# A change to a kernel

A Trainium2 kernel in Tile. Each change is traced through the code before it is run; then its result is given, and at the end why.

## The inputs

From the reference program:

~~~python
kernel_name = 'mk_metaformer_d2_conv_nchw128_67af74'
~~~

The reference program's inputs, by name, type and shape:

~~~text
x: float32 [4, 128, 128, 128]
L0_conv_w_off: float32 [18, 128, 3, 3]
L0_conv_w_conv: float32 [128, 128, 3, 3]
L0_ffn_router_w: float32 [128, 8]
L0_ffn_router_b: float32 [8]
L0_ffn_expert_w: float32 [8, 128, 128]
L0_ffn_expert_b: float32 [8, 128]
L1_conv_alphas: float32 [128, 128]
L1_conv_betas: float32 [128, 128]
L1_ffn_gate_w: float32 [64, 128]
L1_ffn_gate_b: float32 [64]
L1_ffn_weight1: float32 [64, 129, 512]
L1_ffn_weight2: float32 [64, 513, 128]
~~~

## The kernel

This version passes the check below. Parts that the changes do not touch are left out, as marked.

~~~python
from contextlib import ExitStack
import concourse.bass as bass
import concourse.tile as tile
from concourse import mybir
from concourse.masks import make_identity
from concourse._compat import with_exitstack
F32 = mybir.dt.float32
I32 = mybir.dt.int32
U32 = mybir.dt.uint32
AF = mybir.ActivationFunctionType
ALU = mybir.AluOpType
AX = mybir.AxisListType
PSUM = bass.MemoryType.PSUM
DRAM = bass.MemoryType.DRAM
P = 128
NB = 4
NTOK = P * P
E0 = 8
E1 = 64
HID = 512
NJ = HID // P
TOPK = 8
TAPS = 9
EPS_C = 1e-6
EPS_T = 1e-5
RB = 8
# ... lines 27 to 37 stand in the diff
    def __getattr__(self, name):
        issue = getattr(self.engine, name)
        def issued(*args, **kwargs):
            return self.tc.keep_in_program_order(issue(*args, **kwargs))
        return issued
class Engines:
    def __init__(self, tc):
        nc = tc.nc
# ... lines 46 to 51 stand in the diff
        y, z = 1 + 2 * g, 126 - 2 * g
        groups.append(([y, y + 1, z, z + 1], [3, 2, 1, 0], [(0, y, 2), (2, z, 2)]))
    groups.append(([63, 64, 65, 0], [2, 1, 0, 3], [(0, 63, 3), (3, 0, 1)]))
    return groups
@with_exitstack
def metaformer_kernel(
    ctx: ExitStack,
    tc: tile.TileContext,
    x: bass.AP,
    w_off: bass.AP,
    w_conv: bass.AP,
    router_w: bass.AP,
    router_b: bass.AP,
    expert_w: bass.AP,
    expert_b: bass.AP,
    alphas: bass.AP,
    gate_w: bass.AP,
    gate_b: bass.AP,
    weight1: bass.AP,
    weight2: bass.AP,
    out: bass.AP,
):
    nc = tc.nc
    out_cm = out.rearrange("b c h w -> b c (h w)")
    const = ctx.enter_context(tc.tile_pool(name="const", bufs=1))
    dram = ctx.enter_context(tc.tile_pool(name="dram", bufs=1, space=DRAM))
    ident = const.tile([P, P], F32, name="ident")
    make_identity(nc, ident)
    eps_c = const.tile([P, 1], F32, name="eps_c")
    nc.vector.memset(eps_c, EPS_C)
    eps_t = const.tile([P, 1], F32, name="eps_t")
    nc.vector.memset(eps_t, EPS_T)
    x2_d = dram.tile([NB * NTOK, P], F32, name="x2_d")
    log_d = [dram.tile([2 * E1, NTOK], F32, name=f"log_d{p}") for p in range(NB // 2)]
    def rstd_of(pool, mv, n, eps, tag):
        r = pool.tile([P, n], F32, name=f"{tag}_rs", tag=f"{tag}_rs")
        nc.scalar.activation(r, mv[:, :, 1], AF.Sqrt, bias=eps)
        nc.vector.reciprocal(r, r)
        return r
    def layernorm(pool, src, dst, n, eps, tag):
        st = pool.tile([P, n, 6], F32, name=f"{tag}_st", tag=f"{tag}_st")
        mv = pool.tile([P, n, 2], F32, name=f"{tag}_mv", tag=f"{tag}_mv")
        for i in range(n):
            nc.vector.bn_stats(st[:, i, :], src(i))
            nc.vector.bn_aggr(mv[:, i, :], st[:, i, :])
        r = rstd_of(pool, mv, n, eps, tag)
        nb = pool.tile([P, n], F32, name=f"{tag}_nb", tag=f"{tag}_nb")
        nc.vector.scalar_tensor_tensor(nb, mv[:, :, 0], -1.0, r, ALU.mult, ALU.mult)
        for i in range(n):
            nc.scalar.activation(
                dst(i), src(i), AF.Identity, bias=nb[:, i : i + 1], scale=r[:, i : i + 1]
            )
    with ExitStack() as main:
        wts = main.enter_context(tc.tile_pool(name="wts", bufs=1))
# ... lines 106 to 120 stand in the diff
                self.table = tabs.tile([TW * TC, 2 * P], F32, name=f"table{b}", tag="table")
# ... lines 122 to 131 stand in the diff
                    out=self.xc[t], in_=x[self.b, :, t * RB : (t + 1) * RB, :]
                )
            def border(self):
                eng.sync.dma_start(
                    out=self.grid[0:P, 0 : TC : TC - 1, :],
                    in_=zeros.rearrange("p (j e) -> p j e", j=2),
                )
                eng.sync.dma_start(
                    out=self.grid[P:TW, 0 : TC : TC - 1, :],
                    in_=zeros[0:1].rearrange("p (j e) -> p j e", j=2),
                )
        first = Image(0)
        first.load(0)
        first.load(1)
        woff_sb = wts.tile([P, TAPS, 32], F32, name="woff_sb")
        nc.vector.memset(woff_sb, 0.0)
        nc.sync.dma_start(out=woff_sb[:, :, 0 : 2 * TAPS], in_=w_off)
        wconv_sb = wts.tile([P, TAPS, P], F32, name="wconv_sb")
        nc.sync.dma_start(out=wconv_sb, in_=w_conv)
        rw_sb = wts.tile([P, E0], F32, name="rw_sb")
        nc.sync.dma_start(out=rw_sb, in_=router_w)
        rb_bc = wts.tile([P, E0], F32, name="rb_bc")
        nc.sync.dma_start(out=rb_bc, in_=router_b.unsqueeze(0).to_broadcast([P, E0]))
        ew_sb = wts.tile([P, E0, P], F32, name="ew_sb")
        nc.sync.dma_start(out=ew_sb, in_=expert_w.rearrange("e d c -> d e c"))
        eb_sb = wts.tile([4 * E0, 4, P], F32, name="eb_sb")
        nc.vector.memset(eb_sb, 0.0)
        for s in range(4):
            nc.sync.dma_start(out=eb_sb[s * E0 : (s + 1) * E0, s, :], in_=expert_b)
# ... lines 161 to 167 left out
        nc.sync.dma_start(out=gb_sb, in_=gate_b.unsqueeze(1))
        flip = wts.tile([P, P], F32, name="flip")
        nc.gpsimd.memset(flip, 0.0)
        for base in (0, -P):
            nc.gpsimd.affine_select(
                out=flip,
                in_=flip,
                compare_op=ALU.not_equal,
                fill=1.0,
                base=base,
                pattern=[[1, P]],
                channel_multiplier=1,
            )
        by_i = wts.tile([P, CB, 3, 3], I32, name="by_i")
        nc.gpsimd.iota(by_i, pattern=[[1, CB], [1, 3], [0, 3]], base=0, channel_multiplier=0)
        by = wts.tile([P, CB, TAPS], F32, name="by")
        nc.vector.tensor_copy(by, by_i.rearrange("p y a b -> p y (a b)"))
        bx_i = wts.tile([P, 3, 3], I32, name="bx_i")
        nc.gpsimd.iota(bx_i, pattern=[[0, 3], [1, 3]], base=0, channel_multiplier=1)
        bx = wts.tile([P, TAPS], F32, name="bx")
        nc.vector.tensor_copy(bx, bx_i.rearrange("p a b -> p (a b)"))
        e_i = wts.tile([P, E0], I32, name="e_i")
        nc.gpsimd.iota(e_i, pattern=[[1, E0]], base=0, channel_multiplier=0)
        e_f = wts.tile([P, E0], F32, name="e_f")
        nc.vector.tensor_copy(e_f, e_i)
        def stats_tile(pool, n, tag):
            return pool.tile([P, n, 2], F32, name=f"{tag}_mv", tag=f"{tag}_mv")
        def stats(pool, src, mv, tag):
            st = pool.tile([P, 6], F32, name=f"{tag}_st", tag=f"{tag}_st")
            eng.vector.bn_stats(st, src)
            eng.vector.bn_aggr(mv, st)
# ... lines 199 to 205 stand in the diff
            return r, nb
        def normalise(src, dst, n, rn):
            r, nb = rn
            for i in range(n):
                eng.scalar.activation(
                    dst(i), src(i), AF.Identity, bias=nb[:, i : i + 1], scale=r[:, i : i + 1]
                )
        def transposes(src, n, by=None):
            tr = bank([P, n, P], "tr")
            for i in range(n):
                if by is None:
                    eng.tensor.transpose(tr[:, i, :], src(i), ident)
                else:
                    eng.tensor.matmul(
# ... lines 220 to 226 stand in the diff
            if t == 0:
                eng.vector.memset(xp[:, 0:2, :], 0.0)
                eng.vector.memset(ent[:, 0, :], 0.0)
            if last:
                eng.vector.memset(xp[:, 2:3, :], 0.0)
                eng.vector.memset(ent[:, 1, :], 0.0)
            else:
                eng.vector.memset(xp[:, 2:, 0 : P + 2 : P + 1], 0.0)
                if t == 0 and 0 not in im.xc:
                    im.load(0)
# ... lines 237 to 274 stand in the diff
            )
# ... lines 276 to 304 stand in the diff
            for a, z in ((y0, cut), (cut, y1)):
                if z > a:
                    c = a // CB
                    if c not in im.off:
                        im.off[c] = pa.tile(
                            [P, CB, 2 * TAPS], F32, name=f"off{im.b}_{c}", tag="off"
                        )
                    i = a - (i0 - 1)
                    eng.vector.tensor_copy(
# ... lines 314 to 321 stand in the diff
            up = pt.tile([P, CB, TAPS], F32, name=f"up{which}", tag="up")
            w = pt.tile([P, 2, CB, TAPS], F32, name=f"w{which}", tag=f"w{which}")
# ... lines 324 to 337 stand in the diff
            off = im.off.pop(q).rearrange("p y (k d) -> p y k d", d=2)
            py = pt.tile([P, CB, TAPS], F32, name="py", tag="py")
            eng.vector.scalar_tensor_tensor(
                py, by, float(q * CB), off[:, :, :, 0], ALU.add, ALU.add
            )
            px = pt.tile([P, CB, TAPS], F32, name="px", tag="px")
# ... lines 344 to 350 stand in the diff
            eng.vector.tensor_copy(im.index[:, rows, :], xlo)
            im.weight[q] = pw.tile(
                [P, CB, TAPS, 4], F32, name=f"weight{im.b}_{q}", tag="weight", bufs=3 * P // CB // 2
# ... lines 354 to 378 stand in the diff
                self.rows, self.minus, self.runs = rows, minus, runs
            def begin(self):
# ... lines 381 to 437 stand in the diff
                            stop=(v == 3),
# ... lines 439 to 480 stand in the diff
            i8 = pb.tile([P, 4, E0], U32, name="i8", tag="i8")
            for s in range(4):
                eng.vector.max(out=m8[:, s, :], in_=lg[:, s, :])
# ... lines 484 to 498 stand in the diff
                oh.rearrange("p s j e -> p (s j) e"),
                e_f.unsqueeze(1).to_broadcast([P, 8, E0]),
# ... lines 501 to 506 stand in the diff
                share.rearrange("p s j -> p (s j)").unsqueeze(2).to_broadcast([P, 8, E0]),
                ALU.mult,
# ... lines 509 to 541 stand in the diff
                        pe[:, e, :],
                        gate[:, s, 4 * h + e : 4 * h + e + 1],
                        x1[:, s, :],
# ... lines 545 to 598 stand in the diff
                    out=log_d[b // 2][h : h + E1, y * P : (y + n) * P],
                    in_=lq[:, s : s + n, :].rearrange("p s c -> p (s c)"),
# ... lines 601 to 670 stand in the diff
    inv_sum = []
    poolT = keep.tile([P, E1, NB], F32, name="poolT")
    with ExitStack() as top:
        big = top.enter_context(tc.tile_pool(name="big", bufs=1))
        sm = top.enter_context(tc.tile_pool(name="sm", bufs=1))
        p_k = top.enter_context(tc.tile_pool(name="p_k", bufs=2, space=PSUM))
        for p in range(NB // 2):
            lo = keep.tile([P, NTOK], F32, name=f"chosen{p}")
            for h in range(4):
                c = slice(h * NTOK // 4, (h + 1) * NTOK // 4)
                nc.sync.dma_start(out=lo[:, c], in_=log_d[p][:, c])
            m8 = sm.tile([P, TOPK], F32, name="km8", tag="km8")
            nc.vector.max(out=m8, in_=lo)
            i8 = sm.tile([P, TOPK], U32, name="ki8", tag="ki8")
            nc.vector.max_index(out=i8, in_max=m8, in_values=lo)
            rest = big.tile([P, NTOK], F32, name="rest", tag="rest")
            nc.vector.match_replace(
                out=rest, in_to_replace=m8, in_values=lo, imm_value=LOWEST
            )
            nc.vector.tensor_tensor(rest, rest, lo, ALU.not_equal)
            nmax = sm.tile([P, 1], F32, name="nmax", tag="nmax")
            nc.vector.tensor_scalar(nmax, m8[:, 0:1], -1.0, None, ALU.mult)
            tot = sm.tile([P, 1], F32, name="tot", tag="tot")
            nc.scalar.activation(lo, lo, AF.Exp, bias=nmax, accum_out=tot)
            nc.vector.tensor_tensor(lo, lo, rest, ALU.mult)
            inv = keep.tile([P, 1], F32, name=f"inv{p}")
            nc.vector.reciprocal(inv, tot)
            chosen.append(lo)
            inv_sum.append(inv)
            val = sm.tile([P, TOPK], F32, name="val", tag="val")
            nc.scalar.activation(val, m8, AF.Exp, bias=nmax)
            nc.vector.tensor_scalar(val, val, inv, None, ALU.mult)
            base = sm.tile([P, 1], F32, name="base", tag="base")
            for h in range(2):
                nc.vector.memset(base[h * E1 : (h + 1) * E1], float((2 * p + h) * NTOK))
            fi = sm.tile([P, TOPK], F32, name="fi", tag="fi")
            nc.vector.tensor_copy(fi, i8)
            nc.vector.tensor_scalar(fi, fi, base, None, ALU.add)
# ... lines 709 to 711 left out
            for k in range(TOPK):
                nc.gpsimd.indirect_dma_start(
                    out=tok[:, k, :],
                    out_offset=None,
                    in_=x2_d,
                    in_offset=bass.IndirectOffsetOnAxis(ap=gi[:, k : k + 1], axis=0),
                )
            layernorm(sm, lambda i: tok[:, i, :], lambda i: tok[:, i, :], TOPK, eps_t, "k")
            nc.vector.tensor_tensor(
                tok, tok, val.unsqueeze(2).to_broadcast([P, TOPK, P]), ALU.mult
            )
            pooled = sm.tile([P, P], F32, name="pooled", tag="pooled")
            nc.vector.tensor_reduce(pooled, tok.rearrange("p k c -> p c k"), AX.X, ALU.add)
            pk = p_k.tile([P, 2, E1], F32, name="pk", tag="pk")
            nc.tensor.transpose(pk.rearrange("p b e -> p (b e)"), pooled, ident)
            nc.scalar.copy(
                poolT[:, :, 2 * p : 2 * p + 2], pk.rearrange("p b e -> p e b")
            )
    outT = keep.tile([P, NB, E1], F32, name="outT")
    with ExitStack() as ffn:
        wp = ffn.enter_context(tc.tile_pool(name="wp", bufs=2))
        fp = ffn.enter_context(tc.tile_pool(name="fp", bufs=1))
        p_h = ffn.enter_context(tc.tile_pool(name="p_h", bufs=2, space=PSUM))
        p_o = ffn.enter_context(tc.tile_pool(name="p_o", bufs=1, space=PSUM))
        p_b = ffn.enter_context(tc.tile_pool(name="p_b", bufs=2, space=PSUM))
# ... lines 737 to 741 left out
        for j in range(NJ):
            pbt = p_b.tile([P, E1], F32, name="pbt", tag="pbt")
            nc.tensor.transpose(pbt, b1[:, j * P : (j + 1) * P], ident[:E1, :E1])
# ... lines 745 to 747 left out
        nc.tensor.transpose(pbt, b2, ident[:E1, :E1])
        nc.vector.tensor_copy(b2T, pbt)
        EC = 4
        po = p_o.tile([P, E1, NB], F32, name="po2", tag="po2")
        for c in range(E1 // EC):
            ce = slice(c * EC, (c + 1) * EC)
# ... lines 754 to 761 left out
            ph = p_h.tile([P, EC, NJ, NB], F32, name="ph", tag="ph")
# ... lines 763 to 771 left out
            hb = wp.tile([P, EC * NJ, NB], F32, name="hb", tag="hb")
            nc.vector.tensor_tensor(
# ... lines 774 to 777 left out
                .unsqueeze(2)
                .to_broadcast([P, EC * NJ, NB]),
                ALU.add,
            )
            nc.scalar.activation(hb, hb, AF.Gelu)
            for e in range(EC):
                for j in range(NJ):
                    nc.tensor.matmul(
                        po[:, c * EC + e, :],
# ... lines 787 to 791 left out
        nc.vector.tensor_tensor(
            outT.rearrange("p b e -> p e b"),
            po,
            b2T.unsqueeze(2).to_broadcast([P, E1, NB]),
            ALU.add,
        )
    with ExitStack() as fin:
        fi = fin.enter_context(tc.tile_pool(name="fin", bufs=3))
        fo = fin.enter_context(tc.tile_pool(name="fo", bufs=1))
        p_f = fin.enter_context(tc.tile_pool(name="p_f", bufs=4, space=PSUM))
        for p in range(NB // 2):
            px = p_f.tile([P, P], F32, name="px2", tag="pf")
            nc.tensor.transpose(
                px, outT[:, 2 * p : 2 * p + 2, :].rearrange("p b e -> p (b e)"), ident
            )
            for h in range(2):
# ... lines 808 to 810 left out
                part = slice(h * E1, (h + 1) * E1)
                nc.vector.tensor_scalar(
                    mine[part], px[part], inv_sum[p][part], None, ALU.mult
                )
                for t in range(P // RB):
                    xt = fi.tile([P, RB, P], F32, name="xt", tag="xt")
                    r0 = b * NTOK + t * RB * P
                    nc.sync.dma_start(
                        out=xt,
                        in_=x2_d[r0 : r0 + RB * P, :].rearrange("(y x) c -> x y c", x=P),
                    )
                    ob = fi.tile([P, RB, P], F32, name="ob", tag="ob")
                    for g in range(RB // 4):
                        c0 = (t * RB + 4 * g) * P
# ... lines 825 to 832 left out
                        for i in range(4):
                            nc.tensor.matmul(
                                pf[:, i, :],
                                lhsT=xt[:, 4 * g + i, :],
                                rhs=ident,
# ... lines 838 to 842 left out
                        else:
                            nc.scalar.copy(ob[:, 4 * g : 4 * g + 4, :], pf)
                    nc.scalar.dma_start(
                        out=out_cm[b, :, t * RB * P : (t + 1) * RB * P],
                        in_=ob.rearrange("p y x -> p (y x)"),
                    )
def kernel(**inputs):
    import numpy as np
    import concourse.bacc as bacc
    from concourse.bass_utils import run_bass_kernel_spmd
    w_off = inputs["L0_conv_w_off"].transpose(1, 2, 3, 0).reshape(P, TAPS, 2 * TAPS)
    w_conv = inputs["L0_conv_w_conv"].transpose(1, 2, 3, 0).reshape(P, TAPS, P)
# ... lines 855 to 870 left out
    for name, a in given.items():
        a = np.ascontiguousarray(a)
        arrays[f"in_{name}"] = a
        args.append(
            nc.dram_tensor(
                f"in_{name}", a.shape, mybir.dt.from_np(a.dtype), kind="ExternalInput"
            ).ap()
        )
    args.append(nc.dram_tensor("out_0", (NB, P, P, P), F32, kind="ExternalOutput").ap())
# ... lines 880 to 883 left out
~~~

## The check

Each version is built for the chip and then run in the instruction-level simulator with its race detector on. The run must end, and the outputs must be finite and agree with the reference within bounds. A version can fail by a data race, a semaphore race, a deadlock, NaN or inf, wrong values, a read of memory that it has not written, or a refusal by the build. The simulator fills memory that was never written with NaN and refuses most reads of bytes that still belong to an earlier tile. Tile gives a tile its slot at its first write; tiles of one tag take their slots in the order in which the code first writes them, while other ready work may be reordered; a deadlock over slots is found when the kernel is built.

## Change 1, to the kernel above

~~~diff
--- before.py
+++ after.py
@@ -27,11 +27,12 @@
 CB = 16
 TW = P + 1
 TC = P + 2
-SPARE = 12
+AHEAD = 9
+FILLS = 3
+BLOCK = 56
 LOWEST = -3.0e38
-HALFWAY = "halfway"
+FILL = "fill"
 DONE = "done"
-PIECES = 229
 class InOrder:
     def __init__(self, tc, engine):
         self.tc, self.engine = tc, engine
@@ -46,6 +47,32 @@
         self.tensor, self.vector = InOrder(tc, nc.tensor), InOrder(tc, nc.vector)
         self.scalar, self.gpsimd = InOrder(tc, nc.scalar), InOrder(tc, nc.gpsimd)
         self.sync = InOrder(tc, nc.sync)
+class Turns:
+    def __init__(self):
+        self.slot = 0
+        self.hop = 1
+        self.jobs = []
+    def start(self, job):
+        self.jobs.append([job, self.slot, False])
+    def resume(self, one):
+        what = next(one[0], DONE)
+        if what is DONE:
+            self.jobs.remove(one)
+            return False
+        one[2] = what is FILL
+        one[1] = self.slot + (0 if one[2] else what)
+        return True
+    def steps(self):
+        for one in self.jobs[:]:
+            while one[1] <= self.slot and not one[2]:
+                if not self.resume(one):
+                    break
+    def fills(self, room):
+        for one in self.jobs[:]:
+            while one[2] and room > 0:
+                room -= 1
+                if not self.resume(one):
+                    break
 def row_groups():
     groups = []
     for g in range(31):
@@ -106,15 +133,17 @@
         pa = main.enter_context(tc.tile_pool(name="pa", bufs=2))
         pt = main.enter_context(tc.tile_pool(name="pt", bufs=1))
         pw = main.enter_context(tc.tile_pool(name="pw", bufs=2))
-        pg = main.enter_context(tc.tile_pool(name="pg", bufs=3))
+        pg = main.enter_context(tc.tile_pool(name="pg", bufs=AHEAD))
         pb = main.enter_context(tc.tile_pool(name="pb", bufs=2))
-        p_x = main.enter_context(tc.tile_pool(name="p_x", bufs=4, space=PSUM))
-        p_t = main.enter_context(tc.tile_pool(name="p_t", bufs=3, space=PSUM))
-        p_cv = main.enter_context(tc.tile_pool(name="p_cv", bufs=1, space=PSUM))
+        p_x = main.enter_context(tc.tile_pool(name="p_x", bufs=2 * FILLS, space=PSUM))
+        p_s = main.enter_context(tc.tile_pool(name="p_s", bufs=1, space=PSUM))
         tabs = main.enter_context(tc.tile_pool(name="tabs", bufs=2, space=DRAM))
         def bank(shape, name):
             return p_x.tile(shape, F32, name=name, tag="bank")
         eng = Engines(tc)
+        turns = Turns()
+        sums = p_s.tile([P, 4, P], F32, name="sums")
+        small = p_s.tile([P, 4 * P], F32, name="small")
         class Image:
             def __init__(self, b):
                 self.b = b
@@ -122,10 +151,12 @@
                 self.grid = self.table.rearrange("(i j) e -> i j e", j=TC)
                 self.index = pw.tile([P, P, TAPS], I32, name=f"index{b}", tag="index")
                 self.weight = {}
-                self.xp = None
-                self.ent = None
                 self.off = {}
                 self.xc = {}
+                self.tails = {}
+                self.normed = 0
+                self.continued = 0
+                self.done = 0
             def load(self, t):
                 self.xc[t] = pa.tile([P, RB, P], F32, name="xc", tag="xc")
                 eng.sync.dma_start(
@@ -199,7 +230,7 @@
         def scales(pool, mv, n, eps, tag):
             r = pool.tile([P, n], F32, name=f"{tag}_rs", tag=f"{tag}_rs")
             eng.scalar.activation(r, mv[:, :, 1], AF.Sqrt, bias=eps)
-            yield
+            yield 1
             eng.vector.reciprocal(r, r)
             nb = pool.tile([P, n], F32, name=f"{tag}_nb", tag=f"{tag}_nb")
             eng.vector.scalar_tensor_tensor(nb, mv[:, :, 0], -1.0, r, ALU.mult, ALU.mult)
@@ -220,7 +251,9 @@
                         tr[:, i, :], lhsT=src(i), rhs=by, is_transpose=True, start=True, stop=True
                     )
             return tr
-        def block(im, t, together):
+        def block(im, t):
+            while im.done < t - 1 or im.continued < t - 1:
+                yield 1
             last = t == P // RB
             xp = pa.tile([P, RB + 2, P + 2], F32, name=f"xp{im.b}_{t}", tag="xp")
             ent = pa.tile([P, RB + 1, P], F32, name=f"ent{im.b}_{t}", tag="ent")
@@ -237,38 +270,48 @@
                 xc = im.xc.pop(t)
                 if (t + 1) * RB < P and t + 1 not in im.xc:
                     im.load(t + 1)
+            im.tails[t] = (ent[:, RB, :], xp[:, RB : RB + 2, :])
+            halves = []
             def half(h):
+                yield FILL
                 tr = transposes(lambda i: xc[:, 4 * h + i, :], 4)
-                yield
+                yield turns.hop
+                raw = pa.tile([P, 4, P], F32, name="raw", tag="raw")
+                eng.scalar.copy(raw, tr)
+                yield 1
                 mv = stats_tile(pa, 4, "a")
                 for i in range(4):
-                    stats(pa, tr[:, i, :], mv[:, i, :], "a")
+                    stats(pa, raw[:, i, :], mv[:, i, :], "a")
+                    if i == 1 and turns.hop > 1:
+                        yield 1
+                yield 1
                 rn = yield from scales(pa, mv, 4, eps_c, "a")
-                yield
-                normalise(lambda i: tr[:, i, :], lambda i: ent[:, 1 + 4 * h + i, :], 4, rn)
-                yield
+                yield 1
+                normalise(lambda i: raw[:, i, :], lambda i: ent[:, 1 + 4 * h + i, :], 4, rn)
+                yield 1
+                yield FILL
                 tr = transposes(lambda i: ent[:, 1 + 4 * h + i, :], 4)
-                yield
+                yield turns.hop
                 eng.scalar.copy(xp[:, 2 + 4 * h : 6 + 4 * h, 1 : P + 1], tr)
+                halves.append(h)
             if not last:
-                yield
-                if together:
-                    pair = [half(0), half(1)]
-                    while pair:
-                        pair = [one for one in pair if next(one, DONE) is not DONE]
-                        if pair:
-                            yield
-                else:
-                    yield from half(0)
-                    yield from half(1)
+                yield 1
+                turns.start(half(0))
+                yield turns.hop
+                turns.start(half(1))
+            while im.normed < t:
+                yield 1
             if t > 0:
-                eng.scalar.copy(ent[:, 0, :], im.ent)
-                eng.scalar.copy(xp[:, 0:2, :], im.xp[:, RB : RB + 2, :])
-            im.xp = xp
+                before = im.tails.pop(t - 1)
+                eng.scalar.copy(ent[:, 0, :], before[0])
+                eng.scalar.copy(xp[:, 0:2, :], before[1])
+                im.continued = t
+            while not last and len(halves) < 2:
+                yield 1
+            im.normed = t + 1
             n = 1 if last else RB
             i0 = t * RB
-            im.ent = ent[:, RB, :]
-            yield
+            yield 1
             pairs = ent[:, 0:2, :].rearrange("p i c -> p (i c)").unsqueeze(1)
             pairs = bass.AP(
                 pairs.tensor, pairs.offset, [pairs.ap[0], [P, n], [1, 2 * P]]
@@ -276,29 +319,32 @@
             eng.sync.dma_start(
                 out=im.grid[i0 : i0 + n, 1 : P + 1, :].rearrange("i x e -> x i e"), in_=pairs
             )
-            yield HALFWAY
+            while im.done < t:
+                yield 1
             m = 1 if last else 2
-            po = bank([P, 2, P], "po")
-            for k in range(TAPS):
-                for j in range(1 if last else 4):
-                    y = j + k // 3
-                    eng.tensor.matmul(
-                        po[32 * j : 32 * j + 32, 0:m, :],
-                        lhsT=woff_sb[:, k, :],
-                        rhs=xp[:, y : y + 4 * m - 3 : 4, k % 3 : k % 3 + P],
-                        start=(k == 0),
-                        stop=(k == TAPS - 1),
-                    )
-                if k % 3 == 2:
-                    yield
             q = 32 if last else P
             os = pa.tile([P, 2, P], F32, name="os", tag="os")
-            eng.scalar.copy(os[0:q, 0:m, :], po[0:q, 0:m, :])
-            yield
+            for i in range(m):
+                po = small[:, 2 * P : 3 * P]
+                for k in range(TAPS):
+                    for j in range(1 if last else 4):
+                        y = j + k // 3 + 4 * i
+                        eng.tensor.matmul(
+                            po[32 * j : 32 * j + 32, :],
+                            lhsT=woff_sb[:, k, :],
+                            rhs=xp[:, y, k % 3 : k % 3 + P],
+                            start=(k == 0),
+                            stop=(k == TAPS - 1),
+                        )
+                yield turns.hop
+                eng.scalar.copy(os[0:q, i, :], po[0:q, :])
+            im.done = t + 1
+            yield 1
+            yield FILL
             tr = bank([P, 2, P], "tr")
             for i in range(m):
                 eng.tensor.transpose(tr[:, i, 0:q], os[0:q, i, :], ident[0:q, 0:q])
-            yield
+            yield turns.hop
             o = tr.rearrange("p i (j o) -> p (i j) o", o=32)
             y0, y1 = max(i0 - 1, 0), i0 - 1 + n
             cut = min(y1, (y0 // CB + 1) * CB)
@@ -314,8 +360,9 @@
                         im.off[c][:, a % CB : a % CB + z - a, :], o[:, i : i + z - a, 0 : 2 * TAPS]
                     )
             if y1 % CB == 0 or (y0 // CB) != (y1 - 1) // CB:
-                yield
+                yield 1
                 yield from positions(im, y0 // CB)
+            im.left -= 1
         def axis_of(pos, which):
             lo = pt.tile([P, CB, TAPS], F32, name=f"lo{which}", tag=f"lo{which}")
             li = pt.tile([P, CB, TAPS], I32, name=f"li{which}", tag="li")
@@ -324,14 +371,14 @@
             eng.vector.tensor_scalar(pos, pos, 0.0, float(TW), ALU.max, ALU.min)
             eng.vector.tensor_copy(li, pos)
             eng.vector.tensor_copy(lo, li)
-            yield
+            yield 1
             eng.vector.tensor_tensor(up, lo, pos, ALU.is_gt)
             eng.vector.tensor_tensor(lo, lo, up, ALU.subtract)
             eng.vector.tensor_scalar(lo, lo, float(TW - 1), None, ALU.min)
-            yield
+            yield 1
             eng.vector.tensor_tensor(w[:, 1], pos, lo, ALU.subtract)
             eng.vector.tensor_scalar(w[:, 0], w[:, 1], -1.0, 1.0, ALU.mult, ALU.add)
-            yield
+            yield 1
             return lo, w
         def positions(im, q):
             rows = slice(q * CB, (q + 1) * CB)
@@ -344,7 +391,7 @@
             eng.vector.tensor_tensor(
                 px, off[:, :, :, 1], bx.unsqueeze(1).to_broadcast([P, CB, TAPS]), ALU.add
             )
-            yield
+            yield 1
             ylo, wy = yield from axis_of(py, "y")
             xlo, wx = yield from axis_of(px, "x")
             eng.vector.scalar_tensor_tensor(xlo, ylo, float(TC), xlo, ALU.mult, ALU.add)
@@ -354,25 +401,17 @@
             )
             for s in range(4):
                 if s % 2 == 0:
-                    yield
+                    yield 1
                 eng.vector.tensor_tensor(
                     im.weight[q][:, :, :, s], wy[:, s % 2], wx[:, s // 2], ALU.mult
                 )
-        def table_of(im, together):
-            under_way = []
+        def table_of(im, pitch):
+            base = turns.slot
+            im.left = P // RB + 1
             for t in range(P // RB + 1):
-                under_way.append(block(im, t, together))
-                halfway = False
-                while not halfway:
-                    for one in list(under_way):
-                        try:
-                            halfway = next(one) == HALFWAY or halfway
-                        except StopIteration:
-                            under_way.remove(one)
-                    yield
-            for one in under_way:
-                for _ in one:
-                    yield
+                while turns.slot < base + int(t * pitch):
+                    yield 1
+                turns.start(block(im, t))
         class Group:
             def __init__(self, im, rows, minus, runs):
                 self.im, self.b = im, im.b
@@ -381,57 +420,63 @@
                 self.xg = pb.tile([P, 4, P], F32, name="xg", tag="xg")
                 for s, y, n in self.runs:
                     eng.sync.dma_start(out=self.xg[:, s : s + n, :], in_=x[self.b, :, y : y + n, :])
-            def sums(self):
-                self.pc = p_cv.tile([P, 4, P], F32, name="pc", tag="pc")
-                self.x1 = pb.tile([P, 4, P], F32, name="x1", tag="x1", bufs=6)
-                self.mv = stats_tile(pb, 4, "b")
+            def pair(self, h):
+                yield turns.hop
+                if h == 0:
+                    self.x1 = pb.tile([P, 4, P], F32, name="x1", tag="x1", bufs=7)
+                    self.mv = stats_tile(pb, 4, "b")
+                eng.scalar.copy(self.x1[:, 2 * h : 2 * h + 2, :], sums[:, 2 * h : 2 * h + 2, :])
+                for s in (2 * h, 2 * h + 1):
+                    yield 1
+                    stats(pb, self.x1[:, s, :], self.mv[:, s, :], "b")
+                if h == 1:
+                    yield 1
+                    turns.start(mixed(self))
         class Row:
             def __init__(self, group, s):
                 self.group, self.s = group, s
                 self.y = group.rows[s]
-            def gather(self):
-                self.g = pg.tile([P, TAPS, 4, P], F32, name="g", tag="g")
-                for k in range(TAPS):
-                    eng.gpsimd.indirect_dma_start(
-                        out=self.g[:, k].rearrange("p s c -> p (s c)"),
-                        out_offset=None,
-                        in_=self.group.im.table,
-                        in_offset=bass.IndirectOffsetOnAxis(
-                            ap=self.group.im.index[:, self.y, k : k + 1], axis=0
-                        ),
-                    )
+            def weights(self):
+                self.w = small[:, 4 * TAPS * self.s : 4 * TAPS * (self.s + 1)]
+                w = self.group.im.weight[self.y // CB]
+                eng.scalar.copy(self.w, w[:, self.y % CB].rearrange("p k s -> p (k s)"))
         class Chunk:
             def __init__(self, row, k0):
                 self.row, self.k0 = row, k0
                 self.shared = k0 > 0
-            def weights(self):
-                self.tr = p_t.tile([P, 4, P], F32, name="trg", tag="trg")
-                w, y = self.row.group.im.weight[self.row.y // CB], self.row.y
+            def gather(self):
+                self.g = pg.tile([P, 3, 4, P], F32, name="g", tag="g")
+                for i in range(3):
+                    k = self.k0 + i
+                    eng.gpsimd.indirect_dma_start(
+                        out=self.g[:, i].rearrange("p s c -> p (s c)"),
+                        out_offset=None,
+                        in_=self.row.group.im.table,
+                        in_offset=bass.IndirectOffsetOnAxis(
+                            ap=self.row.group.im.index[:, self.row.y, k : k + 1], axis=0
+                        ),
+                    )
+            def weighted(self):
                 n = 2 if self.shared else 3
-                self.w = self.tr[:, 3, 0 : 4 * n]
-                eng.scalar.copy(
-                    self.w,
-                    w[:, y % CB, self.k0 : self.k0 + n, :].rearrange("p k s -> p (k s)"),
-                )
-            def weighted(self):
-                k = slice(self.k0, self.k0 + (2 if self.shared else 3))
-                gf = self.row.g[:, k].rearrange("p k s c -> p (k s) c")
+                gf = self.g[:, 0:n].rearrange("p k s c -> p (k s) c")
+                w = self.row.w[:, 4 * self.k0 : 4 * (self.k0 + n)]
                 eng.vector.tensor_tensor(
-                    gf, gf, self.w.unsqueeze(2).to_broadcast(list(gf.shape)), ALU.mult
+                    gf, gf, w.unsqueeze(2).to_broadcast(list(gf.shape)), ALU.mult
                 )
             def weighted_too(self):
-                g, y = self.row.g[:, self.k0 + 2], self.row.y
+                g, y = self.g[:, 2], self.row.y
                 w = self.row.group.im.weight[y // CB]
                 for v in range(4):
                     eng.scalar.activation(
                         g[:, v, :], g[:, v, :], AF.Copy, scale=w[:, y % CB, self.k0 + 2, v : v + 1]
                     )
             def summed(self):
+                self.tr = bank([P, 3, P], "trg")
                 for i in range(3):
                     for v in range(4):
                         eng.tensor.matmul(
                             self.tr[:, i, :],
-                            lhsT=self.row.g[:, self.k0 + i, v, :],
+                            lhsT=self.g[:, i, v, :],
                             rhs=ident,
                             is_transpose=True,
                             start=(v == 0),
@@ -439,42 +484,44 @@
                         )
             def moved(self):
                 self.sT = pb.tile([P, 3, P], F32, name="sT", tag="sT", bufs=3)
-                eng.scalar.copy(self.sT, self.tr[:, 0:3, :])
+                eng.scalar.copy(self.sT, self.tr)
             def convolved(self):
                 group, s = self.row.group, self.row.s
-                pc = group.pc[:, s, :]
                 if self.k0 == 0:
-                    eng.tensor.matmul(pc, lhsT=group.xg[:, s, :], rhs=ident, start=True, stop=False)
+                    eng.tensor.matmul(
+                        sums[:, s, :],
+                        lhsT=group.xg[:, s, :],
+                        rhs=ident,
+                        start=True,
+                        stop=False,
+                    )
                 for i in range(3):
                     eng.tensor.matmul(
-                        pc,
+                        sums[:, s, :],
                         lhsT=self.sT[:, i, :],
                         rhs=wconv_sb[:, self.k0 + i, :],
                         start=False,
                         stop=(self.k0 + i == TAPS - 1),
                     )
-            def kept(self):
-                group, s = self.row.group, self.row.s
-                eng.scalar.copy(group.x1[:, s, :], group.pc[:, s, :])
-            def measured(self):
-                group, s = self.row.group, self.row.s
-                stats(pb, group.x1[:, s, :], group.mv[:, s, :], "b")
+                if self.k0 + 3 == TAPS and s % 2 == 1:
+                    turns.start(group.pair(s // 2))
         def mixed(group):
             b, x1, minus, runs = group.b, group.x1, group.minus, group.runs
             rn = yield from scales(pb, group.mv, 4, eps_t, "b")
-            yield
+            yield 1
             tn = pb.tile([P, 4, P], F32, name="tn", tag="tn")
             normalise(lambda i: x1[:, i, :], lambda i: tn[:, i, :], 4, rn)
-            yield
+            yield 1
+            yield FILL
             tr = transposes(lambda i: tn[:, i, :], 4)
-            yield
+            yield turns.hop
             tnT = pb.tile([P, 4, P], F32, name="tnT", tag="tnT", bufs=3)
             eng.scalar.copy(tnT, tr)
-            yield
-            pl = bank([P, 4, E0], "pl")
+            yield 1
+            pl = small[:, 2 * P - 4 * E0 : 2 * P].rearrange("p (s e) -> p s e", e=E0)
             for s in range(4):
                 eng.tensor.matmul(pl[:, s, :], lhsT=tnT[:, s, :], rhs=rw_sb, start=True, stop=True)
-            yield
+            yield turns.hop
             lg = pb.tile([P, 4, E0], F32, name="lg", tag="lg")
             eng.vector.tensor_tensor(lg, pl, rb_bc.unsqueeze(1).to_broadcast([P, 4, E0]), ALU.add)
             m8 = pb.tile([P, 4, E0], F32, name="m8", tag="m8")
@@ -484,15 +531,15 @@
             share = pb.tile([P, 4, 2], F32, name="share", tag="share")
             e2 = pb.tile([P, 4], F32, name="e2", tag="e2")
             eng.vector.tensor_tensor(e2, m8[:, :, 1], m8[:, :, 0], ALU.subtract)
+            yield 1
             eng.scalar.activation(e2, e2, AF.Exp)
-            yield
             for s in range(4):
                 eng.vector.max_index(out=i8[:, s, :], in_max=m8[:, s, :], in_values=lg[:, s, :])
             ix = pb.tile([P, 4, 2], F32, name="ix", tag="ix")
             eng.vector.tensor_copy(ix, i8[:, :, 0:2])
+            yield 1
             eng.vector.tensor_scalar(share[:, :, 0], e2, 1.0, None, ALU.add)
             eng.vector.reciprocal(share[:, :, 0], share[:, :, 0])
-            yield
             eng.vector.tensor_tensor(share[:, :, 1], e2, share[:, :, 0], ALU.mult)
             oh = pb.tile([P, 4, 2, E0], F32, name="oh", tag="oh")
             eng.vector.tensor_tensor(
@@ -501,6 +548,7 @@
                 ix.rearrange("p s j -> p (s j)").unsqueeze(2).to_broadcast([P, 8, E0]),
                 ALU.is_equal,
             )
+            yield 1
             eng.vector.tensor_tensor(
                 oh.rearrange("p s j e -> p (s j) e"),
                 oh.rearrange("p s j e -> p (s j) e"),
@@ -509,33 +557,39 @@
             )
             gate = pb.tile([P, 4, E0], F32, name="gate", tag="gate")
             eng.vector.tensor_tensor(gate, oh[:, :, 0, :], oh[:, :, 1, :], ALU.add)
-            yield
-            pg_t = bank([4 * E0, P], "pg_t")
+            yield 1
+            pg_t = small[0 : 4 * E0, 3 * P : 4 * P]
             eng.tensor.transpose(pg_t, gate.rearrange("p s e -> p (s e)"), ident)
-            yield
+            yield turns.hop
             gT = pb.tile([4 * E0, P], F32, name="gT", tag="gT")
             eng.scalar.copy(gT, pg_t)
-            yield
-            pbias = bank([P, 4, P], "pbias")
-            eng.tensor.matmul(pbias, lhsT=gT, rhs=eb_sb, start=True, stop=True)
-            yield
-            eng.vector.tensor_tensor(x1, x1, pbias, ALU.add)
-            def expert_half(n):
-                pe = bank([P, 4, P], "pe")
-                h = n % 2
-                eng.tensor.matmul(
-                    pe,
-                    lhsT=tnT[:, n // 2, :],
-                    rhs=ew_sb[:, 4 * h : 4 * h + 4, :],
-                    start=True,
-                    stop=True,
-                )
-                return pe
+            yield 1
+            filled = []
+            def experts():
+                for n in range(9):
+                    yield FILL
+                    pe = bank([P, 4, P], "pe")
+                    h = (n - 1) % 2
+                    eng.tensor.matmul(
+                        pe,
+                        lhsT=tnT[:, (n - 1) // 2, :] if n else gT,
+                        rhs=ew_sb[:, 4 * h : 4 * h + 4, :] if n else eb_sb,
+                        start=True,
+                        stop=True,
+                    )
+                    filled.append((turns.slot + turns.hop, pe))
+                    yield 1
+            turns.start(experts())
             mv = stats_tile(pb, 4, "c")
-            pe = expert_half(0)
-            for n in range(8):
-                yield
-                s, h = n // 2, n % 2
+            for n in range(9):
+                yield 1
+                while not filled or filled[0][0] > turns.slot:
+                    yield 1
+                pe = filled.pop(0)[1]
+                if n == 0:
+                    eng.vector.tensor_tensor(x1, x1, pe, ALU.add)
+                    continue
+                s, h = (n - 1) // 2, (n - 1) % 2
                 for e in range(4):
                     eng.vector.scalar_tensor_tensor(
                         x1[:, s, :],
@@ -545,54 +599,59 @@
                         ALU.mult,
                         ALU.add,
                     )
-                pe = expert_half(n + 1) if n < 7 else None
                 if h == 1:
                     stats(pb, x1[:, s, :], mv[:, s, :], "c")
+            yield 1
             rn = yield from scales(pb, mv, 4, eps_c, "c")
-            yield
+            yield 1
             xn1 = pb.tile([P, 4, P], F32, name="xn1", tag="xn1")
             normalise(lambda i: x1[:, i, :], lambda i: xn1[:, i, :], 4, rn)
-            yield
+            yield 1
+            yield FILL
             tr = transposes(lambda i: xn1[:, i, :], 4, by=flip)
-            yield
+            yield turns.hop
             xfT = pb.tile([P, 4, P], F32, name="xfT", tag="xfT")
             eng.scalar.copy(xfT, tr)
-            yield
+            yield 1
+            yield FILL
             ps = bank([P, 4, P], "ps")
             for s in range(4):
                 eng.tensor.matmul(
                     ps[:, s, :], lhsT=xfT[:, minus[s], :], rhs=aT_sb, start=True, stop=True
                 )
-            yield
+            yield turns.hop
             x2 = pb.tile([P, 4, P], F32, name="x2", tag="x2", bufs=3)
             eng.vector.tensor_tensor(x2, ps, x1, ALU.add)
             mv = stats_tile(pb, 4, "d")
             for s in range(4):
-                if s == 2:
-                    yield
+                if s % 2 == 0:
+                    yield 1
                 stats(pb, x2[:, s, :], mv[:, s, :], "d")
+            yield 1
             rn = yield from scales(pb, mv, 4, eps_t, "d")
-            yield
             for s, y, n in runs:
                 r0 = b * NTOK + y * P
                 eng.sync.dma_start(
                     out=x2_d[r0 : r0 + n * P, :].rearrange("(y x) c -> x y c", x=P),
                     in_=x2[:, s : s + n, :],
                 )
+            yield 1
             tn2 = pb.tile([P, 4, P], F32, name="tn2", tag="tn")
             normalise(lambda i: x2[:, i, :], lambda i: tn2[:, i, :], 4, rn)
-            yield
+            yield 1
+            yield FILL
             tr = transposes(lambda i: tn2[:, i, :], 4)
-            yield
+            yield turns.hop
             tn2T = pb.tile([P, 4, P], F32, name="tn2T", tag="tn2T")
             eng.scalar.copy(tn2T, tr)
-            yield
+            yield 1
+            yield FILL
             pq = bank([E1, 4, P], "pq")
             eng.tensor.matmul(pq, lhsT=gwT_sb, rhs=tn2T, start=True, stop=True)
-            yield
+            yield turns.hop
             lq = pb.tile([E1, 4, P], F32, name="lq", tag="lq")
             eng.scalar.activation(lq, pq, AF.Identity, bias=gb_sb)
-            yield
+            yield 1
             h = (b % 2) * E1
             for s, y, n in runs:
                 eng.sync.dma_start(
@@ -601,70 +660,58 @@
                 )
         groups = row_groups()
         slots = len(groups) * 12
+        total = NB * slots
+        images = {0: first}
         first.border()
-        for _ in table_of(first, together=True):
-            pass
-        images = [first]
-        rows = []
-        for b in range(NB):
-            for rows_of, minus, runs in groups:
-                rows.append((b, rows_of, minus, runs))
-        under_way = []
-        chunks = []
-        def grown():
-            for b, rows_of, minus, runs in rows:
-                group = Group(images[b], rows_of, minus, runs)
-                group.begin()
-                for s in range(4):
-                    row = Row(group, s)
-                    row.gather()
-                    for k0 in range(0, TAPS, 3):
-                        yield Chunk(row, k0)
-        source = grown()
-        ahead = [next(source)]
-        past = [None] * 6
-        n = 0
-        total = NB * slots
-        pieces = None
-        done = 0
-        while n < total or any(past) or under_way:
+        turns.start(table_of(first, pitch=5))
+        while turns.jobs:
+            turns.steps()
+            turns.fills(2 * FILLS)
+            turns.slot += 1
+        def in_turn():
+            for b in range(NB):
+                for rows_of, minus, runs in groups:
+                    if b in images and images[b].left:
+                        raise ValueError("a table is late")
+                    group = Group(images[b], rows_of, minus, runs)
+                    group.begin()
+                    for s in range(4):
+                        row = Row(group, s)
+                        for k0 in range(0, TAPS, 3):
+                            chunk = Chunk(row, k0)
+                            chunk.gather()
+                            yield chunk
+        source = in_turn()
+        chunk = [next(source) for _ in range(AHEAD)]
+        turns.hop = 2
+        start = turns.slot + 2
+        chunk[0].row.weights()
+        n = -1
+        while n < total + 3 or turns.jobs:
+            turns.slot = start + n
             b, k = divmod(n, slots)
-            if k == 0 and b + 1 < NB and n < total:
-                images.append(Image(b + 1))
+            if k == 0 and b + 1 < NB:
+                images[b + 1] = Image(b + 1)
                 images[b + 1].border()
-                pieces, done = table_of(images[b + 1], together=False), 0
-            if pieces is not None and n < total:
-                while pieces is not None and done * (slots - SPARE) < PIECES * (k + 1):
-                    done += 1
-                    if next(pieces, DONE) is DONE:
-                        pieces = None
-            coming = ahead.pop(0) if n < total else None
+                pitch = (slots - AHEAD - BLOCK) / (P // RB)
+                turns.start(table_of(images[b + 1], pitch))
             if n + 1 < total:
-                ahead.append(next(source))
-            past = [coming] + past[:5]
-            weighted, summed, moved, convolved, kept, measured = past
-            if weighted is not None:
-                weighted.weights()
-                weighted.weighted()
-            if summed is not None:
-                summed.summed()
-            if moved is not None:
-                moved.moved()
-            if kept is not None and kept.k0 + 3 == TAPS:
-                kept.kept()
-            if weighted is not None and weighted.shared:
-                weighted.weighted_too()
-            if measured is not None and measured.k0 + 3 == TAPS:
-                measured.measured()
-                if measured.row.s == 3:
-                    under_way.append(mixed(measured.row.group))
-            for one in list(under_way):
-                if next(one, DONE) is DONE:
-                    under_way.remove(one)
-            if convolved is not None:
-                if convolved.k0 == 0 and convolved.row.s == 0:
-                    convolved.row.group.sums()
-                convolved.convolved()
+                chunk[n + 1].weighted()
+            if 0 <= n - 2 < total:
+                chunk[n - 2].moved()
+            turns.steps()
+            if n + 3 < total and (n + 3) % 3 == 0 and n >= 0:
+                chunk[n + 3].row.weights()
+            if n + 1 < total and chunk[n + 1].shared:
+                chunk[n + 1].weighted_too()
+            if 0 <= n < total:
+                chunk[n].summed()
+            turns.fills(FILLS - 1)
+            if 0 <= n - 2 < total:
+                chunk[n - 2].convolved()
+                chunk[n - 2] = None
+            if 0 <= n and len(chunk) < total:
+                chunk.append(next(source))
             n += 1
     keep = ctx.enter_context(tc.tile_pool(name="keep", bufs=1))
     chosen = []
~~~

### Trace

1. Hunks in order:
   - Constants become AHEAD=9, FILLS=3, BLOCK=56; `Turns` replaces the round-robin.
   - `pg` has 9 bufs of smaller tiles. `p_x` has 6 banks. `p_s` holds `sums` and `small`; `p_t` and `p_cv` go.
   - Image gains `tails`, `normed`, `continued`, `done`, `left`.
   - `block` and `half` get gates and a `raw` tile; `po` moves into `small`.
   - `positions` yields a count.
   - Group, Row and Chunk split: per-row weights in `small`, 3-tap gathers, `sums` shared by all groups.
   - `mixed`: `pl` and `pg_t` in `small`, the experts become their own job.
   - The main loop is rewritten.

2. PSUM space. `sums` is 4·128·4 = 2048 B and `small` 512·4 = 2048 B, one bank each; with six `bank` tiles that is 8 of 8. Later PSUM pools open after `main` closes. It fits.

3. SBUF space, bytes per partition rounded to 32.
   - const 576. wts: printed tiles, plus aT 512, gwT 256, gb 32 and zeros 2048 (shapes implied by their uses; lines 161–167 are unseen), about 16672.
   - pa: xp 10432, ent 9216, xc 8192, off 2304, os 2048, raw 4096, small 256 = 36544.
   - pt 5760. pw: 9216 + 12·2304 = 36864. pg: 9·6144 = 55296, as before (3·18432).
   - pb: xg 4096, x1 14336, sT 4608, tn 4096, tnT 6144, xn1, xfT, tn2T and lq 4096 each, x2 6144, gT 1024, the rest about 2500: 59328.
   - Sum 211040. The Trainium skill's SBUF page gives about 208 KiB usable, 212992. About 1.9 KiB remains: tight, but it fits on these lines.

4. Does `bank` run out in program order? Slot n allocates one `trg` in `summed`, then at most FILLS−1 = 2 in `fills`, so 3 per slot. Readers: `moved` of chunk n runs at slot n+2 before `summed`; a filled job yields `turns.hop` = 2, so `one[1]` = n+2 and `steps()` runs its read there, also before `summed`. Entering slot n+2's allocations, only the 3 tiles of n+1 live.
   - Experts: the tuple holds `turns.slot + turns.hop`. At most one `pe` appears per slot, and the consumer polls each slot taking one, so each is read at f+2.
   - Prologue: 6 fills, hop 1, all read in the next slot's steps.
   Every reader precedes the sixth later write, so this closes.

5. Is fill demand met? Per group 5+9 = 14 fills per 12 slots, plus 5 per block every 19.9 slots: about 1.42 per slot against 2. Delays stay at a few slots.

6. `pg` reuse. Nine chunks are gathered first. At n=0, `summed` reads chunk 0, then `chunk.append(next(source))` gathers chunk 9 into its slot. At n it is chunk 9+n after `summed(n)`. The last append is bounded by `len(chunk) < total`.

7. `xp`/`ent`, 2 bufs. Block t waits for `im.done` ≥ t−1 (block t−2's offsets matmuls emitted) and `im.continued` ≥ t−1 (its tail copied by t−1). So t−2's tiles have no later reader.
   `xc` is subtler: `continued = t-1` is set before block t−1's halves have finished, yet block t's `load(t+1)` takes xc_{t−1}'s slot. Prologue by hand: B0 starts its halves at slots 2 and 3, normed=1 at 12, done=1 at 15. B1's transposes are emitted at 8 and 9; B2 passes at 15. B2 starts its second half and sets continued at 17, transposing at 18; B3 needs done=2, at 20. The period is then 9, and `done` trails `normed` by 3 slots, so the transposes always come first. In the main loop blocks are 20 slots apart.

8. `raw` and `a_mv`, 2 bufs: in the prologue H0a and H0b copy at slots 4 and 5 and normalise at 8 and 9. H1a copies at 9, after H0b's older job has run. H1b copies at 10. No third tile lives.

9. `positions`, pt with bufs=1. Closest pair is q=6 (block 14) and q=7 (block 16) in the prologue. With D the slot of block 14's done, its chain runs D+3 to D+12; block 16 writes `py` at D+13. They do not interleave.

10. Is a table late? pitch = (384−9−56)/16 = 19.9; block 16 starts about slot 320 and ends with q=7 near 340. The first gather of the next image falls at k=375. `left` falls from 17 to 0 before that, so the ValueError is not raised. `left` exists by then because `table_of` runs at k=0.

11. `weight`, 12 bufs. Row 0 is in the last group, so chunk 0's tile lives through the whole image. Chunk 7 is free after slot 96, 1 and 6 near 192, 2 and 5 near 288. At the new q=5 (about 265), 5 old and 6 new make 11. Slots come from a free pool, so this holds.

12. `small`. Columns: weights 0–143, `pl` 224–255, `po` 256–383, `pg_t` 384–511: disjoint. Could a `start` break an accumulation? The PSUM page of the Trainium skill says that `first_mm` clears bits over the whole bank in the written quadrants, but not data. `po` is the only multi-matmul group here; its 9 taps are issued with no yield between them on an ordered engine, and its j groups lie in separate quadrants. Weights are only read as data. Row weights: row n/3+1 is copied at slot n (n = 0, 3, …), first read at n+2, overwritten four rows later. Same-bank accesses by different engines within the tile are serialised by Tile.

13. `sums`. Groups for s=0..3 run one after another, three chunks each; a later `start` clears only finished groups' bits. `pair(0)`, started at S, copies at S+3; the next group's s=0 opens at S+7. `pair(1)` copies columns 2–3 at S+3, rewritten from S+7. No value is lost.

14. Other pb tags. x1 lives about 46 slots, 4 of 7 bufs. tnT about 20 slots of 36. xg of group G is last read at 12G+11 and group G+2's load comes at 12G+15. `b_mv` lives about 10 slots. The two `tn` uses are short.

15. Expert indices: n=0 uses gT and eb_sb, n≥1 uses tnT[(n−1)//2] and half (n−1)%2, matching the gate columns. For `po`, y = j + k//3 + 4i reaches 9, inside 10 rows. Each DVE multiply has at most one PSUM input, which the PSUM page of the Trainium skill permits.

16. Forecast: no fault is met. The riskiest access is the six-bank rotation filled to its limit, closed by `one[1] = self.slot + (0 if one[2] else what)` with hop 2 and by `steps` and `moved` coming before `summed`. What doubt remains lies in the narrow SBUF margin.

Verdict before the run: it passes the check (chance of passing: 80 in 100).

### Result

The version passed the check.

## Why change 1 passed

A near version deadlocked:

~~~text
DeadlockException: Deadlock detected!
Tile xp0_3_494 (needed by I-496, InstMemset from kernel.py::42) is waiting for a slot of tag 'xp' of pool 'pa' (bufs=2); all of that tag's slots are held by xp0_1_200, xp0_2_373.
If the tiles on a line above must be live at the same time, raise bufs= for their tag or give some of them another tag.
  line 928, in kernel: with tile.TileContext(nc) as tc:
~~~

From that version to this one (the hunks that bear on the fault; 6 others are left out):

~~~diff
--- before.py
+++ after.py
@@ -156,4 +156,5 @@
                 self.tails = {}
                 self.normed = 0
+                self.continued = 0
                 self.done = 0
             def load(self, t):
@@ -252,5 +253,5 @@
             return tr
         def block(im, t):
-            while im.done < t - 1:
+            while im.done < t - 1 or im.continued < t - 1:
                 yield 1
             last = t == P // RB
@@ -299,6 +300,4 @@
                 yield turns.hop
                 turns.start(half(1))
-                while len(halves) < 2:
-                    yield 1
             while im.normed < t:
                 yield 1
@@ -307,4 +306,7 @@
                 eng.scalar.copy(ent[:, 0, :], before[0])
                 eng.scalar.copy(xp[:, 0:2, :], before[1])
+                im.continued = t
+            while not last and len(halves) < 2:
+                yield 1
             im.normed = t + 1
             n = 1 if last else RB
~~~

The place most easily broken is the two-buffer `xp` ring. Block t takes the slot of block t−2, whose last rows block t−1 still has to copy with `eng.scalar.copy(xp[:, 0:2, :], before[1])`. Two things keep it right: the gate `while im.done < t - 1 or im.continued < t - 1`, and `im.continued = t`, set after the copies and before the wait for `halves`.

The near version gated on `done` alone and waited for both halves before copying. Recounted from its printed lines, block 2 would reach that copy at slot 26, while block 3 passed at slot 20, when `done` became 2. So the memset of `xp0_3` was written first. The message fits: `xp0_3_494` waits while `xp0_1_200` and `xp0_2_373` hold both slots.

The message does not name the closing edge. The same count gives it: block 2's halves still have vector work from slot 20 on, which stands behind that memset in program order, and the copy of `xp0_1`'s tail stands behind that work. Order alone does not deadlock: the memset of `xp0_2`, at slot 15, also came before block 1's copy of `xp0_0`'s tail, at slot 17, yet the message shows `xp0_2` with a slot. The vector work which that copy needed was already issued by then. Here block 2 copies at slot 17.

The rule is that, where an engine is kept in program order, a reused tile's last reader must not need work that stands behind the next tile's first write on that engine; here issuing the reader before that write makes sure of it. It comes from the build's slot handling and the message, not from a skill page.

On a chip. No chip run of this version is shown, and a pass in the simulator leaves that open.

The trace in hindsight. Step 7 decided it, with "So t−2's tiles have no later reader". Two counts are false.

Step 7, "The period is then 9": blocks 2 to 5 pass at slots 15, 20, 29 and 34, so gaps of 5 and 9 alternate.

Step 9, "block 16 writes `py` at D+13. They do not interleave": block 15 is done at D+5 and block 16 at D+6, so `py` is written at D+9, inside D+3 to D+12. Job order protects the single buffers: block 14 runs earlier in each slot, and its last `wy` read, at D+12, precedes block 16's write there.

Step 3 rested on unseen lines; the pass settles that the space fits.

To carry over. When staggered generator jobs share a two-buffer tag and carry a tail forward, check that the gate on a new tile covers the last tail copy of the tile it replaces, and recount the slots for alternating gaps.
